# A change to a kernel

A Trainium2 kernel in raw Bass. Each change is traced through the code before it is run; then its result is given, and at the end why.

## The inputs

From the reference program:

~~~python
kernel_name = 'mk_adaln_ffn_d1_seqx_r4_6b18a5'
_drawn_inputs = setup_inputs
def setup_inputs(seed: int=0):
    np.random.seed(seed)
    _w = jnp.asarray
    def _rec_inputs():
        import jax
        import jax.numpy as jnp
        _rk = jax.random.key(seed)
        x = -0.000125 + 0.9999 * jax.random.normal(jax.random.fold_in(_rk, 1), (8, 256, 1024), jnp.float32)
        _lenS = 256 - jax.random.randint(jax.random.fold_in(_rk, 7), (8,), 0, max(1, 256 // 4) + 1, jnp.int32)
        _lenS2 = 256 - jax.random.randint(jax.random.fold_in(_rk, 8), (8,), 0, max(1, 256 // 4) + 1, jnp.int32)
        itok_B_3_7 = jax.random.randint(jax.random.fold_in(_rk, 11), (8,), 3, 8, jnp.int32)
        return (x, itok_B_3_7)
    x, itok_B_3_7 = _rec_inputs()
    def _L0_cond_setup():
        import jax, jax.numpy as jnp
        import numpy as np
        MAX_LORAS, OUT, IN = (8, 1024, 1024)
        B, S = (4, 512)
        key = jax.random.key(seed)
        k1, k2, k3 = jax.random.split(key, 3)
        x = jax.random.normal(k1, (B, S, IN), dtype=jnp.float32)
        weight = jax.random.normal(k2, (MAX_LORAS, OUT, IN), dtype=jnp.float32) * 0.02
        adapter_ids = jax.random.randint(k3, (B,), 0, MAX_LORAS, dtype=jnp.int32)
        return {'x': x, 'weight': weight, 'adapter_ids': adapter_ids}
    _L0_cond_all = _L0_cond_setup()
    _L0_cond_in = {k: v for k, v in _L0_cond_all.items() if k in ('weight',)}
    del _L0_cond_all
    def _L0_ffn_setup():
        import jax, jax.numpy as jnp
        import numpy as np
        NUM_EXPERTS = 4
        HIDDEN = 1024
        RANK = 8
        ALPHA = 8.0
        SCALE = ALPHA / RANK
        key = jax.random.key(seed)
        ks = jax.random.split(key, 6)
        B, T, H, E, R = (4, 1024, HIDDEN, NUM_EXPERTS, RANK)
        x = jax.random.normal(ks[0], (B, T, H), dtype=jnp.float32)
        W_up = jax.random.normal(ks[1], (H, H), dtype=jnp.float32) / np.sqrt(H)
        gate_w = jax.random.normal(ks[2], (E, H), dtype=jnp.float32) / np.sqrt(H)
        expert_bias = jnp.zeros((E,), dtype=jnp.float32)
        lora_A = jax.random.normal(ks[3], (E, R, H), dtype=jnp.float32) / np.sqrt(H)
        lora_B = jax.random.normal(ks[4], (E, H, R), dtype=jnp.float32) * 0.01
        return {'x': x, 'W_up': W_up, 'gate_w': gate_w, 'expert_bias': expert_bias, 'lora_A': lora_A, 'lora_B': lora_B}
    _L0_ffn_all = _L0_ffn_setup()
    _L0_ffn_in = {k: v for k, v in _L0_ffn_all.items() if k in ('W_up', 'gate_w', 'expert_bias', 'lora_A', 'lora_B')}
    del _L0_ffn_all
    return {'x': x, 'itok_B_3_7': itok_B_3_7, 'L0_cond_weight': _L0_cond_in['weight'], 'L0_ffn_W_up': _L0_ffn_in['W_up'], 'L0_ffn_gate_w': _L0_ffn_in['gate_w'], 'L0_ffn_expert_bias': _L0_ffn_in['expert_bias'], 'L0_ffn_lora_A': _L0_ffn_in['lora_A'], 'L0_ffn_lora_B': _L0_ffn_in['lora_B']}
def setup_inputs(seed=0):
    import zlib
    import numpy as np
    out = dict(_drawn_inputs(seed))
    spreads = {'L0_ffn_expert_bias': (0.0, 0.8)}
    factors = {'L0_ffn_gate_w': 4.311, 'L0_ffn_lora_A': 3.694, 'L0_ffn_lora_B': 3.695}
    for name, (base, spread) in spreads.items():
        noise = np.random.default_rng([zlib.crc32(name.encode()), seed]).standard_normal(out[name].shape)
        drawn = base * np.exp(spread * noise) if base else spread * noise
        out[name] = jnp.asarray(drawn.astype(out[name].dtype))
    for name, factor in factors.items():
        out[name] = (out[name] * factor).astype(out[name].dtype)
    return out
~~~

## The kernel

This version passes the check below. Parts that the changes do not touch are left out, as marked.

~~~python
from contextlib import ExitStack
import concourse.bass as bass
from concourse import mybir
P = 128
F32 = mybir.dt.float32
F32R = mybir.dt.float32r
ALU = mybir.AluOpType
AX_X = mybir.AxisListType.X
A11, S1, A12, A22, S2, S3, S4 = range(7)
A21 = S1
B11, B21, B22, T1, T2, T3, T4 = range(7)
B12 = T4
def build(nc, xT, x, ids, w, w_up, gl, lora_b, bias, out):
    B, S, H = x.shape
    KC = H // P
    OC = H // P
    T = S // P
    A = w.shape[0] // OC
    E = bias.shape[1]
    ER = lora_b.shape[0]
    R = ER // E
    GL = ER + E
    Q = OC // 2
    HALF = H // 2
    RAWS = 7
    RING = 4
    AHEAD = 3
    HALVES = 2
    HK = KC // HALVES
    QUARTERS = 4
    QK = KC // QUARTERS
    XQ = 4
    XK = KC // XQ
    XD = 2
    XS = KC // XD
    UNITS = 8
    PLAIN = 2
    QUART = HALF // 2
    GATED = (B11, B21, T2, T3)
    GATES = ((B11, 0), (B21, 1), (T2, 1), (T3, 2))
    THIN = (B22, T1, T4)
    PARTS = 7
    SUMS = 5
    STEPS = 9
    WARM = 18
    BLOCKS = B * OC
    assert T == 2 and 4 * ER == P and HALF == 512 and B >= 4 and 2 * GL <= P
    def splits_at(b, c):
        n = b * OC + c + AHEAD
        if c < OC - AHEAD or (b == 1 and c == 5) or (b > PLAIN and c < OC - 1):
            return (n,) if n < BLOCKS else ()
        return ()
    def splits_after(b):
        done = [n for c in range(OC) for n in splits_at(b, c)]
        return range(done[-1] + 1, min((b + 1) * OC + AHEAD, BLOCKS))
    UNIT_AT = {(0, 5): 0, (0, 6): 1, (0, 7): 2}
    UNITS_AFTER = range(3, UNITS)
    parts_before = [4 * min(b, PLAIN) + PARTS * max(b - PLAIN, 0) for b in range(B + 1)]
    rows_before = [4 * min(b, PLAIN) + 11 * max(b - PLAIN, 0) for b in range(B + 1)]
    sums_before = [SUMS * max(b - PLAIN, 0) for b in range(B + 1)]
    gates_before = [2 * min(b, PLAIN) + 4 * max(b - PLAIN, 0) for b in range(B + 1)]
    products_before = [PARTS * max(b - PLAIN, 0) for b in range(B + 1)]
    with ExitStack() as ctx:
        spot = (nc.sbuf_base + 31) // 32 * 32
        def place(shape):
            nonlocal spot
            at, n = spot, 4
            for d in shape[1:]:
                n *= d
            spot += (n + 31) // 32 * 32
            assert spot <= nc.sbuf_top, (spot, nc.sbuf_top)
            return at
        def sb(name, shape, dt=F32):
            return nc.alloc_sbuf_tensor_at(name, shape, dt, offset=place(shape))
        def sb_over(first, second, shape):
            at = place(shape)
            return (nc.alloc_sbuf_tensor_at(first, shape, F32, offset=at),
                    nc.alloc_sbuf_tensor_at(second, shape, F32R, offset=at))
        w_raw, w_lo = sb_over("w_raw", "w_lo", [P, RAWS, KC * P])
        w_hi = sb("w_hi", [P, RING, KC * P], F32R)
        x_at = place([P, 2, KC, S])
        x_raw = nc.alloc_sbuf_tensor_at("x_raw", [P, 2, KC, S], F32, offset=x_at)
        x_hilo = nc.alloc_sbuf_tensor_at("x_hilo", [P, 2, KC, S], F32R, offset=x_at)
# ... lines 84 to 95 left out
        small = sb("small", [P, 2, S])
# ... lines 97 to 112 left out
        def bank(name):
            return ctx.enter_context(nc.psum_tensor(name, [P, 512], F32))
        ps_y = [bank(f"ps_y{i}") for i in range(2)]
        def banks(name):
            return ctx.enter_context(nc.psum_tensor(name, [P, 2, 512], F32))
        ps_u, ps_v, ps_p = (banks(f"ps_{n}") for n in ("u", "v", "p"))
        ps_plain = {(0, 0): ps_u, (0, 1): ps_p[:, 0, :], (1, 0): ps_v, (1, 1): ps_p[:, 1, :]}
        def out_cols(ps):
            return ps[:, :, 0:QUART]
        def gate_out(ps):
            return ps[:, 1, QUART:QUART + GL]
        def sem(name):
            return ctx.enter_context(nc.semaphore(name))
        x_raw_in = [sem(f"x_raw_in{d}") for d in range(XD)]
        w_raw_in = [sem(f"w_raw_in{s}") for s in range(RAWS)]
        up_raw_in = [sem(f"up_raw_in{u}") for u in range(UNITS)]
        stage_in = {q: sem(f"stage_in{q}") for q in (T1, T2, T3, T4)}
        rows_in = [sem(f"rows_in{t}") for t in range(T)]
        gl_in = sem("gl_in")
        lb_in = sem("lb_in")
        bias_in = sem("bias_in")
        warm_step = sem("warm_step")
        warm_ready = sem("warm_ready")
        x_hi_ready = sem("x_hi_ready")
        x_ready = sem("x_ready")
        w_hi_ready = sem("w_hi_ready")
        w_ready = sem("w_ready")
        block_done = sem("block_done")
        up_hi_ready = sem("up_hi_ready")
# ... lines 142 to 153 left out
        y_small_ready = sem("y_small_ready")
        y_full_ready = sem("y_full_ready")
# ... lines 156 to 163 left out
        zt_done = sem("zt_done")
        zt_ready = sem("zt_ready")
        out_done = sem("out_done")
        row_step = sem("row_step")
        stored = [sem(f"stored{t}") for t in range(T)]
        block = ctx.enter_context(nc.Block())
        def up_hi(q, ks, cols=slice(0, HALF)):
            return wide_hi[:, GATED.index(q), ks, cols] if q in GATED else thin_hi[:, THIN.index(q), ks, cols]
        def up_stage(q, ks):
            return (wide_stage[:, GATED.index(q), ks, 0:HALF] if q in GATED else thin_stage[:, THIN.index(q), ks, :])
        def up_lo(q, ks, cols=slice(0, HALF)):
            return wide_lo[:, GATED.index(q), ks, cols] if q in GATED else thin_lo[:, THIN.index(q), ks, cols]
        def up_raw(q, ks):
            return wide_raw[:, GATED.index(q), ks, 0:HALF] if q in GATED else thin_raw[:, THIN.index(q), ks, :]
        def gate_hi(q):
            return wide_hi[:, GATED.index(q), :, HALF:HALF + GL]
        def gate_lo(q):
            return wide_lo[:, GATED.index(q), :, HALF:HALF + GL]
        def quarter_of(u):
            r, j, h = u // 4, u // 2 % 2, u % 2
            return ((B11, B12), (B21, B22))[r][h], slice(2 * j, 2 * j + 2), (r, h, j)
        def pair(j):
            return slice(2 * j, 2 * j + 2)
        T_ORDER = (T3, T1, T2, T4)
        def t_count(q, j):
            return 2 * T_ORDER.index(q) + j + 1
        SUM_ORDER = (T3, T2, T1, T4)
        def t_sum_count(q, j):
            return 2 * SUM_ORDER.index(q) + j + 1
        @block.sync
        def _(sp):
            def adapter(b):
                i = sp.value_load(ids[0:1, b:b + 1])
                i = i + (i < 0) * A
                i = i * (i > -1)
                i = i + (i > A - 1) * (A - 1 - i)
                return sp.snap(i, min_val=0, max_val=A - 1)
            def load_w(n, i):
                if n >= RAWS:
                    sp.wait_ge(block_done, n - RAWS + 1)
                sp.dma_start(w_raw[:, n % RAWS, :], w[bass.ds(i * OC + n % OC, 1), :, :].rearrange("a p n -> (a p) n")
                             ).then_inc(w_raw_in[n % RAWS], 16)
            def load_x(b):
                sp.wait_ge(block_done, b * OC)
                for d in range(XD):
                    ks = slice(d * XS, (d + 1) * XS)
                    sp.dma_start(x_raw[:, 1, ks, :], xT[b, :, ks, :]).then_inc(x_raw_in[d], 16)
            def load_unit(u):
                q, ks, (r, h, j) = quarter_of(u)
                sp.dma_start(up_raw(q, ks), w_up[r, h, j, :, :].rearrange("p (i n) -> p i n", i=2)
                             ).then_inc(up_raw_in[u], 16)
            def load_stage(q, r, h):
                for j in range(2):
                    sp.dma_start(up_stage(q, pair(j)), w_up[r, h, j, :, :].rearrange("p (i n) -> p i n", i=2)
                                 ).then_inc(stage_in[q], 16)
            def load_rows(b):
                for t in range(T):
                    if b > 0:
                        sp.wait_ge(stored[t], b * 16)
                    sp.dma_start(rows[:, t, :], x[b, t * P:(t + 1) * P, :]).then_inc(rows_in[t], 16)
            def store_rows(b, t, n):
                sp.wait_ge(row_step, rows_before[b] + n)
                sp.dma_start(out[b, t * P:(t + 1) * P, :], rows[:, t, :]).then_inc(stored[t], 16)
            def store_part(b, t, j, n):
                sp.wait_ge(row_step, rows_before[b] + n)
                part = slice(j * HALF, (j + 1) * HALF)
                sp.dma_start(out[b, t * P:(t + 1) * P, part], rows[:, t, part]).then_inc(stored[t], 16)
            def store_quarter(b, t, j, n):
                sp.wait_ge(row_step, rows_before[b] + n)
                part = slice(j * QUART, (j + 1) * QUART)
                sp.dma_start(out[b, t * P:(t + 1) * P, part], rows[:, t, part]).then_inc(stored[t], 16)
            def store_batch(b):
                if b < PLAIN:
                    store_rows(b, 0, 2)
                    store_rows(b, 1, 4)
                else:
                    store_rows(b, 1, 10)
                    store_rows(b, 0, 11)
            def load_blocks(first, stop, i):
                for n in range(first, min(stop, BLOCKS)):
                    if n % OC == 0:
                        i = adapter(n // OC)
                    load_w(n, i)
                return i
            i = adapter(0)
            i = load_blocks(0, 4, i)
            for n in range(4, OC):
                load_unit(n - 4)
                i = load_blocks(n, n + 1, i)
            sp.dma_start(gl_raw[:, 0:2 * Q, :], gl[:, :, :]).then_inc(gl_in, 16)
            for u in range(4, UNITS):
                load_unit(u)
            for k in range(4):
                sp.dma_start(lb_raw[k * ER:(k + 1) * ER, :], lora_b[:, :]).then_inc(lb_in, 16)
            sp.dma_start(bias_sb[:, :], bias[:, :]).then_inc(bias_in, 16)
            i = load_blocks(OC, OC + RAWS - 1, i)
            load_x(1)
            i = load_blocks(OC + RAWS - 1, OC + RAWS, i)
# ... lines 262 to 265 left out
            for b in range(1, B):
                if b == PLAIN:
                    sp.wait_ge(out_done, PLAIN * 4)
                    load_stage(T4, 1, 0)
                store_batch(b - 1)
# ... lines 271 to 280 left out
            store_quarter(B - 1, 0, 3, 13)
            sp.wait_ge(stored[0], (B + 2) * 16)
            sp.wait_ge(stored[1], B * 16)
        @block.gpsimd
        def _(pool):
            pool.memset(eye_f[:, :], 0.0).then_inc(eye_step, 1)
            pool.wait_ge(eye_step, 1)
            pool.affine_select(out=eye_f[:, :], in_=eye_f[:, :], compare_op=ALU.not_equal, fill=1.0,
                               base=0, pattern=[[-1, P]], channel_multiplier=1).then_inc(eye_step, 1)
            for e in range(E):
                pool.memset(rank[:, e:e + 1], float(E - e)).then_inc(rank_ready, 1)
            pool.wait_ge(gl_in, 16)
            pool.tensor_tensor(gl_raw[:, 2 * Q:3 * Q, :], gl_raw[:, Q:2 * Q, :], gl_raw[:, 0:Q, :], ALU.subtract
                               ).then_inc(gl_sum, 1)
        @block.scalar
        def _(act):
            def x_hi(b, q):
                act.wait_ge(x_raw_in[q * XD // XQ], (b + 1) * 16)
                ks = slice(q * XK, (q + 1) * XK)
                act.copy(x_hilo[:, 0, ks, :], x_raw[:, 1, ks, :]).then_inc(x_hi_ready, 1)
            def first_w_hi(q):
                act.wait_ge(w_raw_in[0], 16)
                part = slice(q * QK * P, (q + 1) * QK * P)
                act.copy(w_hi[:, 0, part], w_raw[:, 0, part]).then_inc(w_hi_ready, 1)
            def w_hi_part(n):
                if n >= RING:
                    act.wait_ge(block_done, n - RING + 1)
                act.wait_ge(w_raw_in[n % RAWS], (n // RAWS + 1) * 16)
                for h in range(HALVES):
                    part = slice(h * HK * P, (h + 1) * HK * P)
                    act.copy(w_hi[:, n % RING, part], w_raw[:, n % RAWS, part]
                             ).then_inc(w_hi_ready, QUARTERS // HALVES)
            def unit_hi(u):
                q, ks, _ = quarter_of(u)
                act.wait_ge(up_raw_in[u], 16)
                act.copy(up_hi(q, ks), up_raw(q, ks)).then_inc(up_hi_ready, 1)
            def t_hi(q):
                for j in range(2):
                    act.wait_ge(t_sum, t_sum_count(q, j))
                    act.copy(up_hi(q, pair(j)), up_raw(q, pair(j))).then_inc(t_hi_ready, 1)
            def y_small(b, c):
                act.wait_ge(block_done, b * OC + c + 1)
                act.copy(small[:, c % 2, :], ps_y[c % 2][:, S:2 * S]).then_inc(y_small_ready, 1)
            def y_hi_part(p):
                act.copy(y_parts[:, p, :, 0, :], y_raw[:, p, :, 1, :]).then_inc(y_hi_ready, 1)
            def z_back(b):
                for t in range(T):
                    act.wait_ge(zt_done, b * T + t + 1)
                    act.copy(zT[:, t, :], ps_y[t][:, 0:P]).then_inc(zt_ready, 1)
            def gate_high(n):
                q, m = GATES[n]
                act.copy(gate_hi(q), gl_raw[:, m * Q:(m + 1) * Q, :]).then_inc(gl_hi_ready, 1)
            def constants():
                act.wait_ge(gl_sum, 1)
                gate_high(2)
                gate_high(3)
                act.wait_ge(lb_in, 4 * 16)
                act.copy(lb_parts[:, :], lb_raw[:, :]).then_inc(lb_hi_ready, 1)
                act.wait_ge(eye_step, 2)
                act.copy(eye[:, :], eye_f[:, :]).then_inc(eye_ready, 1)
            def first_product(b):
                for c in range(OC):
                    y_small(b, c)
                    for n in splits_at(b, c):
                        w_hi_part(n)
                    if c == 4:
                        act.wait_ge(y_full_ready, b * OC + Q)
                        y_hi_part(A11)
                        if b < PLAIN:
                            y_hi_part(A21)
                    if c == 5 and b >= PLAIN:
                        act.wait_ge(y_sum, sums_before[b] + 1)
                        y_hi_part(S3)
                    if (b, c) in UNIT_AT:
                        unit_hi(UNIT_AT[b, c])
                    if (b, c) == (0, 5):
                        act.wait_ge(gl_in, 16)
                        gate_high(0)
                        gate_high(1)
                    if (b, c) == (1, 7):
                        t_hi(T3)
                    if (b, c) == (2, 3):
                        t_hi(T2)
                    if (b, c) == (2, 5):
                        t_hi(T4)
            def plain(b):
                if b == 0:
                    unit_hi(UNITS_AFTER[0])
                act.wait_ge(y_full_ready, (b + 1) * OC)
                y_hi_part(A12)
                y_hi_part(A22)
                if b == 0:
                    for u in UNITS_AFTER[1:]:
                        unit_hi(u)
                    constants()
                else:
                    t_hi(T1)
                for q in range(XQ):
                    x_hi(b + 1, q)
                w_hi_part(splits_after(b)[0])
                z_back(b)
                for n in splits_after(b)[1:]:
                    w_hi_part(n)
            def strassen(b):
                act.wait_ge(y_sum, sums_before[b] + 3)
                y_hi_part(S2)
                act.wait_ge(y_full_ready, (b + 1) * OC)
                y_hi_part(A12)
                act.wait_ge(y_sum, sums_before[b] + 5)
# ... lines 390 to 392 left out
                if b + 1 < B:
                    for q in range(XQ):
                        x_hi(b + 1, q)
                z_back(b)
                for n in splits_after(b):
                    w_hi_part(n)
            for d in range(XD):
                ks = slice(d * XS, (d + 1) * XS)
                act.dma_start(x_raw[:, 1, ks, :], xT[0, :, ks, :]).then_inc(x_raw_in[d], 16)
            for q in range(XQ):
                x_hi(0, q)
            for q in range(QUARTERS):
                first_w_hi(q)
            for n in range(1, AHEAD):
                w_hi_part(n)
            for b in range(B):
                first_product(b)
                if b < PLAIN:
                    plain(b)
                else:
                    strassen(b)
        @block.vector
        def _(dve):
            def x_lo(b, q):
                dve.wait_ge(x_hi_ready, b * XQ + q + 1)
                ks = slice(q * XK, (q + 1) * XK)
                dve.tensor_tensor(x_hilo[:, 1, ks, :], x_raw[:, 1, ks, :], x_hilo[:, 0, ks, :].bitcast(F32),
                                  ALU.subtract).then_inc(x_ready, 1)
            def first_w_lo(q):
                dve.wait_ge(w_hi_ready, q + 1)
                part = slice(q * QK * P, (q + 1) * QK * P)
                dve.tensor_tensor(w_lo[:, 0, part], w_raw[:, 0, part], w_hi[:, 0, part].bitcast(F32),
                                  ALU.subtract).then_inc(w_ready, 1)
            def w_lo_part(n):
                for h in range(HALVES):
                    dve.wait_ge(w_hi_ready, n * QUARTERS + (h + 1) * (QUARTERS // HALVES))
                    part = slice(h * HK * P, (h + 1) * HK * P)
                    dve.tensor_tensor(w_lo[:, n % RAWS, part], w_raw[:, n % RAWS, part],
                                      w_hi[:, n % RING, part].bitcast(F32), ALU.subtract
                                      ).then_inc(w_ready, QUARTERS // HALVES)
            def unit_lo(u):
                q, ks, _ = quarter_of(u)
                dve.wait_ge(up_hi_ready, u + 1)
                dve.tensor_tensor(up_lo(q, ks), up_raw(q, ks), up_hi(q, ks).bitcast(F32),
                                  ALU.subtract).then_inc(up_ready, 1)
            def t_raw(q, j):
                ks = pair(j)
# ... lines 440 to 458 left out
            def t_lo(q, j):
                dve.wait_ge(t_hi_ready, t_count(q, j))
                dve.tensor_tensor(up_lo(q, pair(j)), up_raw(q, pair(j)),
                                  up_hi(q, pair(j)).bitcast(F32), ALU.subtract).then_inc(t_ready, 1)
            def gate_low(n):
                q, m = GATES[n]
                dve.wait_ge(gl_hi_ready, n + 1)
                dve.tensor_tensor(gate_lo(q), gl_raw[:, m * Q:(m + 1) * Q, :], gate_hi(q).bitcast(F32),
                                  ALU.subtract).then_inc(gl_ready, 1)
            def lora_b_lo():
                dve.wait_ge(lb_hi_ready, 1)
                dve.tensor_tensor(lb_parts[2 * ER:P, :], lb_raw[2 * ER:P, :], lb_parts[2 * ER:P, :].bitcast(F32),
                                  ALU.subtract).then_inc(lb_ready, 1)
            def y_full(b, c):
                p = A11 if c < Q else A12
                dve.wait_ge(y_small_ready, b * OC + c + 1)
                dve.tensor_tensor(y_raw[:, p:p + 2, c % Q, 1, :],
                                  ps_y[c % 2][:, 0:S].rearrange("p (t n) -> p t n", t=T),
                                  small[:, c % 2, :].rearrange("p (t n) -> p t n", t=T), ALU.add
                                  ).then_inc(y_full_ready, 1)
            def y_add(to, a, c, op, ks=slice(0, Q)):
                dve.tensor_tensor(y_raw[:, to, ks, 1, :], y_raw[:, a, ks, 1, :], y_raw[:, c, ks, 1, :], op
                                  ).then_inc(y_sum, 1)
            def y_lo_part(b, n, p):
                dve.wait_ge(y_hi_ready, parts_before[b] + n)
                dve.tensor_tensor(y_parts[:, p, :, 1, :], y_raw[:, p, :, 1, :], y_parts[:, p, :, 0, :].bitcast(F32),
                                  ALU.subtract).then_inc(y_ready, 1)
            def add_row(b, t, j, ps, after=0):
                part = slice(j * HALF, (j + 1) * HALF)
                if after:
                    dve.wait_ge(row_step, rows_before[b] + after)
                row = rows[:, t, part].rearrange("p (h n) -> p h n", h=2)
                dve.tensor_tensor(row, ps, row, ALU.add).then_inc(row_step, 1)
            def choose(b):
                def link(i, ins):
                    ins.then_inc(z_step, 1)
                    dve.wait_ge(z_step, b * (STEPS - 1) + i)
# ... lines 496 to 519 left out
                for t in range(T):
                    twice = zm[:, t, :].unsqueeze(1).to_broadcast([P, 2, ER])
                    dve.tensor_tensor(quads[:, t, :, 1, :], twice, quads[:, t, :, 0, :].bitcast(F32), ALU.subtract
                                      ).then_inc(z_parts_ready, 1)
            def first_product(b):
                for c in range(OC):
                    if c == OC - 1 and b >= PLAIN:
                        dve.wait_ge(y_full_ready, b * OC + c)
                        y_add(S2, A22, S3, ALU.subtract, slice(0, Q - 1))
                    y_full(b, c)
                    if c == 3 and b >= PLAIN:
                        dve.wait_ge(y_full_ready, b * OC + Q)
                        y_add(S3, A11, A21, ALU.subtract)
                        dve.wait_ge(y_sum, sums_before[b] + 1)
                    for n in splits_at(b, c):
                        w_lo_part(n)
                    if c == 4:
                        y_lo_part(b, 1, A11)
                        if b < PLAIN:
                            y_lo_part(b, 2, A21)
                    if (b, c) == (0, 6):
                        gate_low(0)
                        gate_low(1)
                    if (b, c) in UNIT_AT:
                        unit_lo(UNIT_AT[b, c])
                    if b == 1 and c >= 4:
                        t_raw((T3, T2)[(c - 4) // 2], c % 2)
                    if b == PLAIN and c in (2, 3):
                        t_raw(T4, c - 2)
                    if b == PLAIN and c in (4, 5):
                        if c == 4:
                            dve.wait_ge(t_sum, t_sum_count(T4, 1))
                        t_lo(T2, c - 4)
                    if b == PLAIN and c == 6:
                        t_lo(T4, 0)
            def plain(b):
                if b == 0:
                    unit_lo(UNITS_AFTER[0])
                y_lo_part(b, 3, A12)
                y_lo_part(b, 4, A22)
                if b == 0:
                    for u in UNITS_AFTER[1:]:
                        unit_lo(u)
                    gate_low(2)
                    gate_low(3)
                    lora_b_lo()
                else:
                    for j in range(2):
                        t_raw(T1, j)
                    for j in range(2):
                        t_lo(T3, j)
                    for j in range(2):
                        t_lo(T1, j)
                for q in range(XQ):
                    x_lo(b + 1, q)
                dve.wait_ge(z_done, b + 1)
                dve.tensor_copy(zg[:, 0, :], gate_out(ps_u)).then_inc(g_step, 1)
                dve.tensor_copy(zg[:, 1, :], gate_out(ps_v)).then_inc(g_step, 1)
                dve.wait_ge(g_step, gates_before[b] + 2)
                choose(b)
                for n in splits_after(b):
                    w_lo_part(n)
                for i, (t, j) in enumerate(((0, 0), (0, 1), (1, 0), (1, 1))):
                    dve.wait_ge(rows_in[t], (b + 1) * 16)
                    dve.wait_ge(out_done, b * 4 + i + 1)
                    add_row(b, t, j, out_cols(ps_plain[t, j]) if j == 0 else
                            ps_plain[t, j].rearrange("p (h n) -> p h n", h=2))
            def strassen(b):
                dve.wait_ge(y_full_ready, (b + 1) * OC)
                y_add(S2, A22, S3, ALU.subtract, slice(Q - 1, Q))
                dve.wait_ge(y_sum, sums_before[b] + 3)
# ... lines 591 to 596 left out
                dve.wait_ge(product_done, products_before[b] + 1)
                dve.tensor_copy(g_kept[:, 0, :], gate_out(ps_u)).then_inc(g_step, 1)
                add_row(b, 0, 0, out_cols(ps_u))
                y_lo_part(b, 4, A12)
# ... lines 601 to 604 left out
                dve.wait_ge(product_done, products_before[b] + 2)
                dve.tensor_copy(g_kept[:, 1, :], gate_out(ps_v)).then_inc(g_step, 1)
                add_row(b, 1, 1, out_cols(ps_v))
                add_row(b, 1, 0, out_cols(ps_v))
# ... lines 609 to 611 left out
                dve.wait_ge(g_step, gates_before[b] + 2)
                dve.tensor_tensor(zg[:, 1, :], gate_out(ps_u), g_kept[:, 1, :], ALU.add).then_inc(g_step, 1)
                add_row(b, 1, 0, out_cols(ps_u), after=3)
                add_row(b, 1, 1, out_cols(ps_u), after=2)
# ... lines 616 to 618 left out
                dve.wait_ge(product_done, products_before[b] + 4)
                dve.tensor_tensor(zg[:, 0, :], gate_out(ps_p), g_kept[:, 0, :], ALU.add).then_inc(g_step, 1)
                dve.wait_ge(g_step, gates_before[b] + 4)
                choose(b)
# ... lines 623 to 644 left out
                else:
                    dve.wait_ge(row_step, rows_before[b] + 8)
                    for h in range(2):
                        dve.wait_ge(product_done, products_before[b] + 7 + h)
                        part = slice(HALF + h * QUART, HALF + (h + 1) * QUART)
                        dve.tensor_tensor(rows[:, 0, part], ps_u[:, h, 0:QUART], rows[:, 0, part], ALU.add
                                          ).then_inc(row_step, 1)
            dve.memset(warm_f[:, :], 0.0).then_inc(warm_step, 1)
            dve.wait_ge(warm_step, 1)
            dve.tensor_copy(warm[:, :], warm_f[:, :]).then_inc(warm_ready, 1)
            for q in range(XQ):
                x_lo(0, q)
            for q in range(QUARTERS):
                first_w_lo(q)
            for n in range(1, AHEAD):
                w_lo_part(n)
            for b in range(B):
                first_product(b)
                if b < PLAIN:
                    plain(b)
                else:
                    strassen(b)
        @block.tensor
        def _(pe):
            def warm_up():
                pe.wait_ge(warm_ready, 1)
                for _ in range(WARM):
                    pe.matmul(ps_y[0][:, :], warm[:, 0:P], warm[:, :], start=True, stop=True)
            def first_product(b):
                for c in range(OC):
                    n = b * OC + c
                    if n >= 2:
                        pe.wait_ge(y_full_ready, n - 1)
                    if c == 1 and b > PLAIN:
                        pe.wait_ge(row_step, rows_before[b] - 3)
                    for k in range(KC):
                        if n == 0 and k % QK == 0:
                            pe.wait_ge(w_hi_ready, k // QK + 1)
                        elif k % HK == 0:
                            pe.wait_ge(w_ready, n * QUARTERS + (k // HK + 1) * (QUARTERS // HALVES))
                        if c == 0 and k % XK == 0:
                            pe.wait_ge(x_ready, b * XQ + k // XK + 1)
                        if k % 2 == 0:
                            for i in (k, k + 1):
                                pe.matmul(ps_y[c % 2][:, :], w_hi[:, n % RING, i * P:(i + 1) * P], x_hilo[:, :, i, :],
                                          start=(i == 0), stop=False)
                            if n == 0 and k % QK == 0:
                                pe.wait_ge(w_ready, k // QK + 1)
                            for i in (k, k + 1):
                                last = pe.matmul(ps_y[c % 2][:, S:2 * S], w_lo[:, n % RAWS, i * P:(i + 1) * P],
                                                 x_hilo[:, 0, i, :], start=False, stop=(i == KC - 1))
                    last.then_inc(block_done, 1)
            def quarter_wide(ps, p, q, k, start, stop, gated):
                for n, (y, up) in enumerate(((0, up_hi), (0, up_lo), (1, up_hi))):
                    for h in range(2):
                        end = (h + 1) * QUART + (GL if h == 1 and gated else 0)
                        last = pe.matmul(ps[:, h, 0:end - h * QUART], y_parts[:, p, k, y, :],
                                         up(q, k, slice(h * QUART, end)), start=start and n == 0,
                                         stop=stop and n == 2, skip_group_check=True)
                return last
            def quarter(ps, p, q, k, start, stop):
                pe.matmul(ps, y_parts[:, p, k, 0, :], up_hi(q, k), start=start, stop=False,
                          skip_group_check=True)
                pe.matmul(ps, y_parts[:, p, k, 0, :], up_lo(q, k), start=False, stop=False,
                          skip_group_check=True)
                return pe.matmul(ps, y_parts[:, p, k, 1, :], up_hi(q, k), start=False, stop=stop,
                                 skip_group_check=True)
            def transpose_z(b):
                for t in range(T):
                    pe.wait_ge(z_parts_ready, b * T + t + 1)
                    pe.matmul(ps_y[t][:, 0:P], z_parts[:, t, :], eye[:, :], start=True, stop=True
                              ).then_inc(zt_done, 1)
            def add_lora(b, t, j, ps, start=False):
                pe.wait_ge(zt_ready, b * T + t + 1)
                pe.matmul(ps, zT[:, t, :], lb_parts[:, j * HALF:(j + 1) * HALF],
                          start=start, stop=True, skip_group_check=True).then_inc(out_done, 1)
            def add_lora_wide(b, t, j, ps, start=False):
                pe.wait_ge(zt_ready, b * T + t + 1)
                for h in range(2):
                    first = j * HALF + h * QUART
                    last = pe.matmul(ps[:, h, 0:QUART], zT[:, t, :], lb_parts[:, first:first + QUART],
                                     start=start, stop=True, skip_group_check=True)
                last.then_inc(out_done, 1)
            def plain(b):
                def term(t, j, c):
                    left = ((A11, A12), (A21, A22))[t][c // Q]
                    right = ((B11, B12), (B21, B22))[c // Q][j]
                    if j == 0:
                        return quarter_wide(ps_plain[t, j], left, right, c % Q, c == 0, False, True)
                    return quarter(ps_plain[t, j], left, right, c % Q, c == 0, False)
                if b == 0:
                    pe.wait_ge(gl_ready, 2)
                for c in range(OC):
                    if b == 0 and c % 2 == 0:
                        pe.wait_ge(up_ready, c + 2)
                    if c == 0:
                        pe.wait_ge(y_ready, parts_before[b] + 2)
                    if c == Q:
                        pe.wait_ge(y_ready, parts_before[b] + 4)
                    term(0, 1, c)
                    term(0, 0, c)
                    last = term(1, 0, c)
                last.then_inc(z_done, 1)
                if b == 0:
                    pe.wait_ge(eye_ready, 1)
                    pe.wait_ge(lb_ready, 1)
                for c in range(OC):
                    if c == Q + 2:
                        transpose_z(b)
                    term(1, 1, c)
                add_lora_wide(b, 0, 0, ps_plain[0, 0])
                add_lora(b, 0, 1, ps_plain[0, 1])
                add_lora_wide(b, 1, 0, ps_plain[1, 0])
                add_lora(b, 1, 1, ps_plain[1, 1])
            def product(b, n, ps, p, q, start):
                for k in range(Q):
                    last = quarter_wide(ps, p, q, k, start and k == 0, False, True)
                last.then_inc(product_done, 1)
            def product_thin(b, n, ps, p, q, start):
                for k in range(Q):
                    last = quarter(ps, p, q, k, start and k == 0, False)
                    if n == 6 and k == 1:
                        transpose_z(b)
                last.then_inc(product_done, 1)
            def product_last(ps, p, q):
                for h in range(2):
                    cols = slice(h * QUART, (h + 1) * QUART)
                    for k in range(Q):
                        for n, (y, up) in enumerate(((0, up_hi), (0, up_lo), (1, up_hi))):
                            last = pe.matmul(ps[:, h, 0:QUART], y_parts[:, p, k, y, :], up(q, k, cols), start=False,
                                             stop=k == Q - 1 and n == 2, skip_group_check=True)
                    last.then_inc(product_done, 1)
            def strassen(b):
                y_before = parts_before[b]
# ... lines 779 to 808 left out
                if b < B - 1:
# ... lines 810 to 812 left out
                    product_thin(b, 7, ps_u[:, 0, :], S4, B22, False)
                else:
                    pe.wait_ge(row_step, rows_done + 8)
                    add_lora_wide(b, 0, 1, ps_u, True)
                    pe.wait_ge(y_ready, y_before + 7)
                    product_last(ps_u, S4, B22)
            warm_up()
            for b in range(B):
                first_product(b)
                if b < PLAIN:
                    plain(b)
                else:
                    strassen(b)
def kernel(x, itok_B_3_7, L0_cond_weight, L0_ffn_W_up, L0_ffn_gate_w, L0_ffn_expert_bias, L0_ffn_lora_A,
           L0_ffn_lora_B):
# ... lines 828 to 833 left out
    B, S, H = x.shape
    A = w.shape[0]
    E, R, _ = lora_a.shape
    C = H // P
# ... lines 838 to 849 left out
    args = {k: nc.dram_tensor(f"{k}_dram", a.shape, mybir.dt.from_np(a.dtype), kind="ExternalInput").ap()
            for k, a in arrays.items()}
    out = nc.dram_tensor("out_dram", x.shape, F32, kind="ExternalOutput").ap()
# ... lines 853 to 856 left out
~~~

## The check

Each version is built for the chip and then run in the instruction-level simulator with its race detector on. The run must end, and the outputs must be finite and agree with the reference within bounds. A version can fail by a data race, a semaphore race, a deadlock, NaN or inf, wrong values, a read of memory that it has not written, or a refusal by the build. The simulator fills memory that was never written with NaN and refuses most reads of bytes that still belong to an earlier tile.

## Change 1, to the kernel above

~~~diff
--- before.py
+++ after.py
@@ -42,10 +42,12 @@
     PARTS = 7
     SUMS = 5
     STEPS = 9
-    WARM = 18
+    WARM = 11
     BLOCKS = B * OC
     assert T == 2 and 4 * ER == P and HALF == 512 and B >= 4 and 2 * GL <= P
     def splits_at(b, c):
+        if b == 0:
+            return (OC - 1,) if c == 0 else ()
         n = b * OC + c + AHEAD
         if c < OC - AHEAD or (b == 1 and c == 5) or (b > PLAIN and c < OC - 1):
             return (n,) if n < BLOCKS else ()
@@ -53,7 +55,7 @@
     def splits_after(b):
         done = [n for c in range(OC) for n in splits_at(b, c)]
         return range(done[-1] + 1, min((b + 1) * OC + AHEAD, BLOCKS))
-    UNIT_AT = {(0, 5): 0, (0, 6): 1, (0, 7): 2}
+    UNIT_AT = {(0, 2): 2}
     UNITS_AFTER = range(3, UNITS)
     parts_before = [4 * min(b, PLAIN) + PARTS * max(b - PLAIN, 0) for b in range(B + 1)]
     rows_before = [4 * min(b, PLAIN) + 11 * max(b - PLAIN, 0) for b in range(B + 1)]
@@ -116,6 +118,9 @@
         def banks(name):
             return ctx.enter_context(nc.psum_tensor(name, [P, 2, 512], F32))
         ps_u, ps_v, ps_p = (banks(f"ps_{n}") for n in ("u", "v", "p"))
+        ps_open = [ps[:, i, :] for ps in (ps_u, ps_v, ps_p) for i in range(2)] + [ps[:, :] for ps in ps_y]
+        def y_bank(b, c):
+            return ps_open[c] if b == 0 else ps_y[c % 2]
         ps_plain = {(0, 0): ps_u, (0, 1): ps_p[:, 0, :], (1, 0): ps_v, (1, 1): ps_p[:, 1, :]}
         def out_cols(ps):
             return ps[:, :, 0:QUART]
@@ -128,6 +133,8 @@
         up_raw_in = [sem(f"up_raw_in{u}") for u in range(UNITS)]
         stage_in = {q: sem(f"stage_in{q}") for q in (T1, T2, T3, T4)}
         rows_in = [sem(f"rows_in{t}") for t in range(T)]
+        w_half_in = sem("w_half_in")
+        half_done = sem("half_done")
         gl_in = sem("gl_in")
         lb_in = sem("lb_in")
         bias_in = sem("bias_in")
@@ -167,6 +174,13 @@
         row_step = sem("row_step")
         stored = [sem(f"stored{t}") for t in range(T)]
         block = ctx.enter_context(nc.Block())
+        def wait_for_use(engine, n):
+            if n < OC // 2:
+                engine.wait_ge(half_done, n + 1)
+            elif n < OC:
+                engine.wait_ge(block_done, 2 * (n - OC // 2) + 2)
+            else:
+                engine.wait_ge(block_done, n + 1)
         def up_hi(q, ks, cols=slice(0, HALF)):
             return wide_hi[:, GATED.index(q), ks, cols] if q in GATED else thin_hi[:, THIN.index(q), ks, cols]
         def up_stage(q, ks):
@@ -200,9 +214,23 @@
                 return sp.snap(i, min_val=0, max_val=A - 1)
             def load_w(n, i):
                 if n >= RAWS:
-                    sp.wait_ge(block_done, n - RAWS + 1)
+                    wait_for_use(sp, n - RAWS)
                 sp.dma_start(w_raw[:, n % RAWS, :], w[bass.ds(i * OC + n % OC, 1), :, :].rearrange("a p n -> (a p) n")
                              ).then_inc(w_raw_in[n % RAWS], 16)
+            def load_pair(n, i):
+                if n >= RAWS:
+                    wait_for_use(sp, n - RAWS)
+                h, c = n // (OC // 2), 2 * n % OC
+                depth = slice(h * HK * P, (h + 1) * HK * P)
+                if n > 0:
+                    sp.dma_start(w_raw[:, n % RAWS, :].rearrange("p (a n) -> p a n", a=2),
+                                 w[bass.ds(i * OC + c, 2), :, depth].rearrange("a p n -> p a n")
+                                 ).then_inc(w_raw_in[n % RAWS], 16)
+                else:
+                    for a in range(2):
+                        sp.dma_start(w_raw[:, 0, a * HK * P:(a + 1) * HK * P],
+                                     w[bass.ds(i * OC + a, 1), :, depth].rearrange("a p n -> (a p) n")
+                                     ).then_inc(w_half_in if a == 0 else w_raw_in[0], 16)
             def load_x(b):
                 sp.wait_ge(block_done, b * OC)
                 for d in range(XD):
@@ -246,10 +274,13 @@
                     load_w(n, i)
                 return i
             i = adapter(0)
-            i = load_blocks(0, 4, i)
+            for n in range(3):
+                load_pair(n, i)
+            sp.dma_start(x_raw[:, 1, XS:KC, :], xT[0, :, XS:KC, :]).then_inc(x_raw_in[1], 16)
+            load_pair(3, i)
             for n in range(4, OC):
                 load_unit(n - 4)
-                i = load_blocks(n, n + 1, i)
+                load_pair(n, i)
             sp.dma_start(gl_raw[:, 0:2 * Q, :], gl[:, :, :]).then_inc(gl_in, 16)
             for u in range(4, UNITS):
                 load_unit(u)
@@ -298,13 +329,17 @@
                 act.wait_ge(x_raw_in[q * XD // XQ], (b + 1) * 16)
                 ks = slice(q * XK, (q + 1) * XK)
                 act.copy(x_hilo[:, 0, ks, :], x_raw[:, 1, ks, :]).then_inc(x_hi_ready, 1)
-            def first_w_hi(q):
+            def first_w_hi():
+                act.wait_ge(w_half_in, 16)
+                for q in range(2):
+                    part = slice(q * QK * P, (q + 1) * QK * P)
+                    act.copy(w_hi[:, 0, part], w_raw[:, 0, part]).then_inc(w_hi_ready, 1)
                 act.wait_ge(w_raw_in[0], 16)
-                part = slice(q * QK * P, (q + 1) * QK * P)
-                act.copy(w_hi[:, 0, part], w_raw[:, 0, part]).then_inc(w_hi_ready, 1)
+                part = slice(HK * P, KC * P)
+                act.copy(w_hi[:, 0, part], w_raw[:, 0, part]).then_inc(w_hi_ready, 2)
             def w_hi_part(n):
                 if n >= RING:
-                    act.wait_ge(block_done, n - RING + 1)
+                    wait_for_use(act, n - RING)
                 act.wait_ge(w_raw_in[n % RAWS], (n // RAWS + 1) * 16)
                 for h in range(HALVES):
                     part = slice(h * HK * P, (h + 1) * HK * P)
@@ -320,7 +355,7 @@
                     act.copy(up_hi(q, pair(j)), up_raw(q, pair(j))).then_inc(t_hi_ready, 1)
             def y_small(b, c):
                 act.wait_ge(block_done, b * OC + c + 1)
-                act.copy(small[:, c % 2, :], ps_y[c % 2][:, S:2 * S]).then_inc(y_small_ready, 1)
+                act.copy(small[:, c % 2, :], y_bank(b, c)[:, S:2 * S]).then_inc(y_small_ready, 1)
             def y_hi_part(p):
                 act.copy(y_parts[:, p, :, 0, :], y_raw[:, p, :, 1, :]).then_inc(y_hi_ready, 1)
             def z_back(b):
@@ -396,15 +431,19 @@
                 z_back(b)
                 for n in splits_after(b):
                     w_hi_part(n)
-            for d in range(XD):
-                ks = slice(d * XS, (d + 1) * XS)
-                act.dma_start(x_raw[:, 1, ks, :], xT[0, :, ks, :]).then_inc(x_raw_in[d], 16)
-            for q in range(XQ):
+            act.dma_start(x_raw[:, 1, 0:XS, :], xT[0, :, 0:XS, :]).then_inc(x_raw_in[0], 16)
+            for q in range(XQ // XD):
                 x_hi(0, q)
-            for q in range(QUARTERS):
-                first_w_hi(q)
-            for n in range(1, AHEAD):
+            first_w_hi()
+            for n in range(1, OC // 2):
                 w_hi_part(n)
+            for q in range(XQ // XD, XQ):
+                x_hi(0, q)
+            for n in (4, 5):
+                w_hi_part(n)
+            unit_hi(0)
+            w_hi_part(6)
+            unit_hi(1)
             for b in range(B):
                 first_product(b)
                 if b < PLAIN:
@@ -418,11 +457,12 @@
                 ks = slice(q * XK, (q + 1) * XK)
                 dve.tensor_tensor(x_hilo[:, 1, ks, :], x_raw[:, 1, ks, :], x_hilo[:, 0, ks, :].bitcast(F32),
                                   ALU.subtract).then_inc(x_ready, 1)
-            def first_w_lo(q):
-                dve.wait_ge(w_hi_ready, q + 1)
-                part = slice(q * QK * P, (q + 1) * QK * P)
-                dve.tensor_tensor(w_lo[:, 0, part], w_raw[:, 0, part], w_hi[:, 0, part].bitcast(F32),
-                                  ALU.subtract).then_inc(w_ready, 1)
+            def first_w_lo():
+                for first, stop, count in ((0, QK, 1), (QK, HK, 2), (HK, KC, 4)):
+                    dve.wait_ge(w_hi_ready, count)
+                    part = slice(first * P, stop * P)
+                    dve.tensor_tensor(w_lo[:, 0, part], w_raw[:, 0, part], w_hi[:, 0, part].bitcast(F32), ALU.subtract
+                                      ).then_inc(w_ready, 2 if first == HK else 1)
             def w_lo_part(n):
                 for h in range(HALVES):
                     dve.wait_ge(w_hi_ready, n * QUARTERS + (h + 1) * (QUARTERS // HALVES))
@@ -473,7 +513,7 @@
                 p = A11 if c < Q else A12
                 dve.wait_ge(y_small_ready, b * OC + c + 1)
                 dve.tensor_tensor(y_raw[:, p:p + 2, c % Q, 1, :],
-                                  ps_y[c % 2][:, 0:S].rearrange("p (t n) -> p t n", t=T),
+                                  y_bank(b, c)[:, 0:S].rearrange("p (t n) -> p t n", t=T),
                                   small[:, c % 2, :].rearrange("p (t n) -> p t n", t=T), ALU.add
                                   ).then_inc(y_full_ready, 1)
             def y_add(to, a, c, op, ks=slice(0, Q)):
@@ -652,12 +692,18 @@
             dve.memset(warm_f[:, :], 0.0).then_inc(warm_step, 1)
             dve.wait_ge(warm_step, 1)
             dve.tensor_copy(warm[:, :], warm_f[:, :]).then_inc(warm_ready, 1)
-            for q in range(XQ):
+            for q in range(XQ // XD):
                 x_lo(0, q)
-            for q in range(QUARTERS):
-                first_w_lo(q)
-            for n in range(1, AHEAD):
+            first_w_lo()
+            for n in range(1, OC // 2):
                 w_lo_part(n)
+            for q in range(XQ // XD, XQ):
+                x_lo(0, q)
+            for n in (4, 5):
+                w_lo_part(n)
+            unit_lo(0)
+            w_lo_part(6)
+            unit_lo(1)
             for b in range(B):
                 first_product(b)
                 if b < PLAIN:
@@ -670,17 +716,39 @@
                 pe.wait_ge(warm_ready, 1)
                 for _ in range(WARM):
                     pe.matmul(ps_y[0][:, :], warm[:, 0:P], warm[:, :], start=True, stop=True)
+            def open_product():
+                for h in range(HALVES):
+                    for c in range(OC):
+                        m = h * OC + c
+                        n = m // 2
+                        for k in range(h * HK, (h + 1) * HK, 2):
+                            if c == 0:
+                                pe.wait_ge(x_ready, k // XK + 1)
+                            if m > 0:
+                                pe.wait_ge(w_ready, 2 * (m + 1))
+                            else:
+                                pe.wait_ge(w_hi_ready, k // QK + 1)
+                            at = [(c % 2 * HK + i % HK) * P for i in (k, k + 1)]
+                            for i in range(2):
+                                pe.matmul(ps_open[c], w_hi[:, n % RING, at[i]:at[i] + P], x_hilo[:, :, k + i, :],
+                                          start=(k + i == 0), stop=False)
+                            if m == 0:
+                                pe.wait_ge(w_ready, k // QK + 1)
+                            for i in range(2):
+                                last = pe.matmul(ps_open[c][:, S:2 * S], w_lo[:, n % RAWS, at[i]:at[i] + P],
+                                                 x_hilo[:, 0, k + i, :], start=False, stop=(k + i == KC - 1))
+                        if h == 1:
+                            last.then_inc(block_done, 1)
+                        elif c % 2 == 1:
+                            last.then_inc(half_done, 1)
             def first_product(b):
                 for c in range(OC):
                     n = b * OC + c
-                    if n >= 2:
-                        pe.wait_ge(y_full_ready, n - 1)
+                    pe.wait_ge(y_full_ready, n - 1)
                     if c == 1 and b > PLAIN:
                         pe.wait_ge(row_step, rows_before[b] - 3)
                     for k in range(KC):
-                        if n == 0 and k % QK == 0:
-                            pe.wait_ge(w_hi_ready, k // QK + 1)
-                        elif k % HK == 0:
+                        if k % HK == 0:
                             pe.wait_ge(w_ready, n * QUARTERS + (k // HK + 1) * (QUARTERS // HALVES))
                         if c == 0 and k % XK == 0:
                             pe.wait_ge(x_ready, b * XQ + k // XK + 1)
@@ -688,8 +756,6 @@
                             for i in (k, k + 1):
                                 pe.matmul(ps_y[c % 2][:, :], w_hi[:, n % RING, i * P:(i + 1) * P], x_hilo[:, :, i, :],
                                           start=(i == 0), stop=False)
-                            if n == 0 and k % QK == 0:
-                                pe.wait_ge(w_ready, k // QK + 1)
                             for i in (k, k + 1):
                                 last = pe.matmul(ps_y[c % 2][:, S:2 * S], w_lo[:, n % RAWS, i * P:(i + 1) * P],
                                                  x_hilo[:, 0, i, :], start=False, stop=(i == KC - 1))
@@ -734,6 +800,7 @@
                     return quarter(ps_plain[t, j], left, right, c % Q, c == 0, False)
                 if b == 0:
                     pe.wait_ge(gl_ready, 2)
+                    pe.wait_ge(y_full_ready, 6)
                 for c in range(OC):
                     if b == 0 and c % 2 == 0:
                         pe.wait_ge(up_ready, c + 2)
@@ -818,7 +885,10 @@
                     product_last(ps_u, S4, B22)
             warm_up()
             for b in range(B):
-                first_product(b)
+                if b == 0:
+                    open_product()
+                else:
+                    first_product(b)
                 if b < PLAIN:
                     plain(b)
                 else:
~~~

### Trace

**Step 1. Hunks in order.**
- `WARM` 18→11: fewer warm-up matmuls into `ps_y[0]`.
- `splits_at`: batch 0 gives only split 7, at c=0. `UNIT_AT` becomes `{(0, 2): 2}`.
- `ps_open`/`y_bank`: batch 0 uses eight PSUM banks (ps_u, ps_v, ps_p, ps_y), one per c.
- New semaphores `w_half_in`, `half_done`. `wait_for_use` maps a slot number to its release count.
- `load_w` uses it. `load_pair` fills w_raw slots 0..7 with half-depth pairs. SP loads the second half of x.
- ACT: `first_w_hi`, `w_hi_part` and `y_small` (bank) change, as does the prologue order.
- DVE: `first_w_lo`, `y_full` (bank) and the prologue change.
- PE: `open_product` replaces `first_product(0)`. The n==0 branches and `if n >= 2` go. `plain(0)` gains `y_full_ready, 6`.

**Step 2. Split schedule.** Is each n split exactly once? The prologues do 0, 1–3, 4, 5, 6, and `splits_at(0, 0)` gives 7. `splits_after(0)` is range(8, min(11, 64)) = 8, 9, 10. For b=1, c=0..4 give 11..15 and c=5 gives 16. No gap and no repeat, on both ACT and DVE. Units: 0 and 1 in the prologue, 2 at (0,2), 3..7 in `plain(0)`, in the same order on both engines, so `up_hi_ready, u + 1` still matches.

**Step 3. Pair layout.** `h, c = n // 4, 2 * n % 8`: n=0 is h=0, blocks 0,1; n=3 is blocks 6,7; n=4 is h=1, blocks 0,1; n=7 is h=1, blocks 6,7. `depth` is columns 0:512 or 512:1024. In PE, m = 8h + c and n = m // 2, and `at` is `(c % 2 * HK + i % HK) * P`. For m=11 (h=1, c=3, n=5), k=6 gives (4+2)*128 = 768, the second half of the slot, depth block 6. Destination and source are both [128, 2, 512]. The largest source index is 56+6+1 = 63. The layout agrees.

**Step 4. w_ready counts.** Slot 0 posts 1, 2, then 4; each later part adds 2. PE waits `2 * (m + 1)`: m=1 needs 4 (slot 0 whole), m=2 needs 6 (first half of slot 1), m=8 needs 18 (first half of slot 4), m=15 needs 32. For m=0 it waits on w_hi_ready 1, 2 and then w_ready 1, 2. All match. x_ready at c=0 asks 1, 2 in h=0 and 3, 4 in h=1; the producers are the four `x_lo` calls in order.

**Step 5. Slot reuse.** Does `wait_for_use` cover the readers? half_done is posted at h=0, c=1,3,5,7, giving 1..4 for slots 0..3. Slots 4..7 are read at h=1, and slot n needs block_done 2(n-4)+2: slot 4 needs 2, slot 7 needs 8. Load 7 into w_raw slot 0 waits half_done 1; load 11 waits block_done 2; load 14 waits 8. w_hi slot 0 for n=4 waits half_done 1, and PE's w_ready wait means DVE has also finished with that w_hi. w_raw_in[0] gets 16 from the a=1 half only, then 32 from pair 7, as ACT expects. These accesses close.

**Step 6. Deadlock.** SP reaches pair 7 needing half_done 1, which needs w_ready 4, which needs pair 0 and x half 0. ACT's parts 4, 5, 6, 7 need half_done 1, 2, 3, 4, and those need w_ready up to 16, already supplied by parts 0..3. `y_small(0, 0)` needs block_done 1, so w_ready 18 and x_ready 4, both from DVE prologue work. m=14 needs w_ready 30, from `w_lo_part(7)` after `y_full(0, 0)`, which needs only `y_small(0, 0)`. No cycle.

**Step 7. PSUM.** Eight banks accumulate across two passes. Each starts with `start=(k + i == 0)`, and h=1 continues with False, so first_mm touches each bank once. Banks 0..5 are rewritten in `plain(0)` after `y_full_ready, 6`; banks 6 and 7 by `first_product(1)` at n=8 after y_full_ready 7 and at n=9 after 8. While PE writes bank c+1, ACT and DVE read bank c or lower, and DVE's read of bank c follows ACT's through `y_small_ready`. Banks close.

**Step 8. The removed wait.** `first_product(0)` carried `pe.wait_ge(y_full_ready, n - 1)` for n >= 2. `open_product` has no wait on y_full_ready. It protected the PSUM bank, which no longer needs it here. Did it protect anything else? `small` is `sb("small", [P, 2, S])`, still two slots. ACT writes it:
`act.wait_ge(block_done, b * OC + c + 1)`
`act.copy(small[:, c % 2, :], y_bank(b, c)[:, S:2 * S])`
DVE reads `small[:, c % 2, :]` in `y_full`. Slot 0 is written for c=0, read by y_full(0), then rewritten for c=2. Before the change, block_done 3 implied that PE had seen y_full_ready 1, meaning y_full(0) was complete. That chain is gone.

**Step 9. Is there another path from y_full(0,0) to y_small(0,2)?** ACT's stream between y_small(0,0) and y_small(0,2) is:
- `w_hi_part(7)`, which waits half_done 4 and w_raw_in[0] 32.
- y_small(0,1), which waits block_done 2.
- y_small(0,2), which waits block_done 3.

half_done 4 comes from PE at m=7 with w_ready 16. block_done 3 comes from PE at m=10 with w_ready 22, the first half of slot 5. DVE issues that part in its prologue, before `unit_lo(0)` and before y_full(0,0). The load of pair 7 depends on half_done 1. None of these depends on y_full_ready or on any DVE instruction after y_full(0,0). The path is absent.

**Step 10. The other trips.** y_small(0,3) needs block_done 4 (m=11, w_ready 24), still a prologue part, yet it overwrites slot 1 read by y_full(0,1). y_small(0,4) needs m=12, w_ready 26, again prologue, against y_full(0,2). The first ACT wait that sees DVE is `act.wait_ge(y_full_ready, b * OC + Q)` at c=4, after y_small(0,4); it covers y_small(0,5). y_small(0,6) needs m=14 with w_ready 30, issued after y_full(0,0) only, so y_full(0,4) is unprotected. Several unordered write-after-read pairs exist.

**Step 11. Could engine order help?** ACT and DVE are separate queues. The overview page of the Trainium skill says the engines run in parallel and that unsynchronised access to the same memory is a hazard. The reverse edge `y_small_ready` orders only writer before reader, not the later writer after the reader. DVE's y_full(0,0) also sits behind `w_lo_part(6)` and `unit_lo(1)`, so it may really run late.

**Step 12. Left-out lines.** `choose`, `t_raw`, parts of `strassen` and `kernel` are not visible, but none runs on ACT or DVE before batch 0's y_small sequence. The declaration of `small` is printed and unchanged.

**Step 13. Weighing.** Layout, counts, slot reuse, banks and progress all agree. The fault is the reuse of `small` slot 0 by y_small(0,2) with no order after y_full(0,0). It is missing on every schedule and comes early in the run. Wrong values would need the overlap to happen in time, but a race detector needs only the missing order. The forecast is a data race on `small` in SBUF.

Verdict before the run: it fails with a data race (chance of passing: 5 in 100).

### Result

The version failed with a data race.

~~~text
RaceCondition: Single-core race (core 0)
WRITE(small_68) without proper synchronization with prior op READ(small_68) which is DVE instruction #24, but this WRITE is only synchronized with DVE instructions through #18.
Prior Instruction I-1580 : DVE TensorTensor wait:S[y_small_ready]>=1 out=[dt.float32@y_raw_62_set+128:[[7168, 128], [1024, 2], [1, 128]]] in=[dt.float32@ps_u_set:[[1024, 128], [1, 256]], dt.float32@small_68_set:[[512, 128], [1, 256]]] op=AluOpType.add  update:S[y_full_ready]++1
Current Instruction I-975 : ACT TensorCopy wait:S[block_done]>=3 out=[dt.float32@small_68_set:[[512, 128], [1, 256]]] in=[dt.float32@ps_v_set+256:[[1024, 128], [1, 256]]]  update:S[y_small_ready]++1
~~~

## Trying a fix

Steps 8 to 10 found this fault. The message's WRITE is `y_small(0, 2)`, ACT at `block_done` 3; its READ is `y_full(0, 0)`, DVE #24. ACT is synchronized only through DVE #18. `y_small` must wait for the slot's previous reader, for every c from 2.

~~~diff
--- before.py
+++ after.py
@@ -356,4 +356,6 @@
             def y_small(b, c):
                 act.wait_ge(block_done, b * OC + c + 1)
+                if b == 0 and c >= 2:
+                    act.wait_ge(y_full_ready, c - 1)
                 act.copy(small[:, c % 2, :], y_bank(b, c)[:, S:2 * S]).then_inc(y_small_ready, 1)
             def y_hi_part(p):
~~~

Count c - 1 is reached when `y_full(0, c - 2)` ends, the last reader of slot c % 2. That read needs only `y_small` c - 2 and earlier ACT halves, so no cycle appears; split 7 and both `y_hi_part` calls precede the waits that need them. Batch 1 is covered by the wait in `first_product(1)`. The eight banks stay. The main risk is a second fault hidden behind the first, perhaps in left-out lines. Chance of passing: 88 in 100.

The patched version passed the check.

The run confirms that ordering ACT behind DVE's read removes the race and that no second fault shows in the check; the patched version was not run on a chip. The patch cures the fault and keeps each part of the change, giving up only ACT's freedom to overwrite `small` early. "for every c from 2" is too wide: at c=5 the `act.wait_ge(y_full_ready, b * OC + Q)` of c=4 already covers slot 1.

## Why change 1 failed

A staging slot may be rewritten only after its previous reader has finished. In the kernel before the change, PE's `pe.wait_ge(y_full_ready, n - 1)` supplied that order for `small` through `block_done`.

The rule comes from the code's semaphores, together with the Trainium skill's overview on engines that run in parallel. A chip is exposed too: a late DVE would add block 2's partial to block 0's sum. Whether the timing actually does that was not run.

The trace in hindsight. The forecast before the first run was right. Steps 8 and 9 decided it, and the path that ends at `w_ready` 22 agrees with the message.

Step 7 is false where it says "banks 6 and 7 by `first_product(1)`": `transpose_z(0)` in `plain(0)` rewrites `ps_y[0]` and `ps_y[1]` earlier. Its `z_parts_ready` wait closes that, since DVE posts it after all eight batch 0 `y_full` calls. Step 1 is false where it says that `load_pair` fills w_raw slots 0..7: `RAWS` is 7, so the pairs are 0..7, the slots are 0..6, and pair 7 goes into slot 0, as step 5 has it. Step 1 also calls the argument of `wait_for_use` a slot number, and step 5 writes "Slots 4..7" and "slot 7"; for batch 0's weights both are pair numbers (from `OC` on the argument is a block number), and the counts given in step 5 are right.

The further pairs in step 10 recount correctly, but the message names only c=2. Step 10 is false where it calls the `y_full_ready` wait at c=4 the first ACT wait that sees DVE: `half_done` and `block_done` already carry DVE's `w_ready` posts, which is how the message has ACT synchronized through #18. It is the first that sees a `y_full`. The patched version orders all of them. Its pass also settles, for the check, the doubts over progress, layout and slot reuse. The finding did not rest on left-out lines.

To carry over. When a change gives each block its own PSUM bank and drops the producer's wait for the consumer, list every other buffer that wait protected. A two-slot staging buffer such as `small` still needs each reuse ordered after its previous reader, by a wait that remains or by a new one.
